# Moving one gather in sixty-four from the Pool queue to register-addressed row loads on the SP queue, with the Vector main loop restructured to a 32-group body

A Trainium2 kernel in raw Bass, reviewed for correctness before it was run.

## The reference

~~~python
import numpy as np
import jax
import jax.numpy as jnp
def _softmax(x, axis=-1):
    return jax.nn.softmax(x, axis=axis)
def _gelu(x):
    return jax.nn.gelu(x, approximate=True)
def _silu(x):
    return jax.nn.silu(x)
def _sigmoid(x):
    return jax.nn.sigmoid(x)
def _layernorm(x, axis=-1, eps=1e-05):
    m = jnp.mean(x, axis=axis, keepdims=True)
    v = jnp.var(x, axis=axis, keepdims=True)
    return (x - m) / jnp.sqrt(v + eps)
def _scatter_add(tgt, idx, src, axis=0):
    return tgt.at[idx].add(src)
def _segment_sum(src, seg, n):
    return jax.ops.segment_sum(src, seg, n)
kernel_name = 'mk_gnn_preln_d1_gnn_r8_98e71b'
def setup_inputs(seed: int=0):
    np.random.seed(seed)
    _w = jnp.asarray
    def _rec_inputs():
        import jax
        import jax.numpy as jnp
        _gk = jax.random.key(seed)
        x = -0.0005121 + 1.001 * jax.random.normal(jax.random.fold_in(_gk, 1), (12500, 64), jnp.float32)
        _s = jax.random.randint(jax.random.fold_in(_gk, 2), (100000,), 0, 12500, jnp.int32)
        _d = jax.random.randint(jax.random.fold_in(_gk, 3), (100000,), 0, 12500, jnp.int32)
        _loop = jnp.arange(12500, dtype=jnp.int32)
        src = jnp.concatenate([_s, _d, _loop])
        dst = jnp.concatenate([_d, _s, _loop])
        _o = jnp.argsort(dst, stable=True)
        src = src[_o]
        dst = dst[_o]
        edge_weight1 = jax.random.uniform(jax.random.fold_in(_gk, 12), (212500, 1), jnp.float32, 0.0, 0.999999)
        return (x, src, dst, edge_weight1)
    x, src, dst, edge_weight1 = _rec_inputs()
    def _L0_gnn_setup():
        import jax, jax.numpy as jnp
        import numpy as np
        N_NODES = 6250
        N_EDGES = 100000
        NODE_NF = 64
        HIDDEN_NF = 128
        def _linear_params(key, fan_in, fan_out):
            kw, kb = jax.random.split(key)
            bound = 1.0 / np.sqrt(fan_in)
            W = jax.random.uniform(kw, (fan_in, fan_out), minval=-bound, maxval=bound, dtype=jnp.float32)
            b = jax.random.uniform(kb, (fan_out,), minval=-bound, maxval=bound, dtype=jnp.float32)
            return (W, b)
        key = jax.random.key(seed)
        ks = jax.random.split(key, 8)
        h = jax.random.normal(ks[0], (N_NODES, NODE_NF), dtype=jnp.float32)
        row = jax.random.randint(ks[1], (N_EDGES,), 0, N_NODES)
        col = jax.random.randint(ks[2], (N_EDGES,), 0, N_NODES)
        dist = jax.random.uniform(ks[3], (N_EDGES, 1), dtype=jnp.float32)
        eW1, eb1 = _linear_params(ks[4], 2 * NODE_NF + 1, HIDDEN_NF)
        eW2, eb2 = _linear_params(ks[5], HIDDEN_NF, HIDDEN_NF)
        nW1, nb1 = _linear_params(ks[6], HIDDEN_NF + NODE_NF, HIDDEN_NF)
        nW2, nb2 = _linear_params(ks[7], HIDDEN_NF, NODE_NF)
        return {'h': h, 'row': row, 'col': col, 'dist': dist, 'eW1': eW1, 'eb1': eb1, 'eW2': eW2, 'eb2': eb2, 'nW1': nW1, 'nb1': nb1, 'nW2': nW2, 'nb2': nb2}
    _L0_gnn_all = _L0_gnn_setup()
    _L0_gnn_in = {k: v for k, v in _L0_gnn_all.items() if k in ('eW1', 'eb1', 'eW2', 'eb2', 'nW1', 'nb1', 'nW2', 'nb2')}
    del _L0_gnn_all
    return {'x': x, 'src': src, 'dst': dst, 'edge_weight1': edge_weight1, 'L0_gnn_eW1': _L0_gnn_in['eW1'], 'L0_gnn_eb1': _L0_gnn_in['eb1'], 'L0_gnn_eW2': _L0_gnn_in['eW2'], 'L0_gnn_eb2': _L0_gnn_in['eb2'], 'L0_gnn_nW1': _L0_gnn_in['nW1'], 'L0_gnn_nb1': _L0_gnn_in['nb1'], 'L0_gnn_nW2': _L0_gnn_in['nW2'], 'L0_gnn_nb2': _L0_gnn_in['nb2']}
def reference(x, src, dst, edge_weight1, L0_gnn_eW1, L0_gnn_eb1, L0_gnn_eW2, L0_gnn_eb2, L0_gnn_nW1, L0_gnn_nb1, L0_gnn_nW2, L0_gnn_nb2):
    import jax
    import jax.numpy as jnp
    def _L0_gnn_ref(h, row, col, dist, eW1, eb1, eW2, eb2, nW1, nb1, nW2, nb2):
        import jax, jax.numpy as jnp
        import numpy as np
        N_NODES = 6250
        N_EDGES = 100000
        NODE_NF = 64
        HIDDEN_NF = 128
        def _linear_params(key, fan_in, fan_out):
            kw, kb = jax.random.split(key)
            bound = 1.0 / np.sqrt(fan_in)
            W = jax.random.uniform(kw, (fan_in, fan_out), minval=-bound, maxval=bound, dtype=jnp.float32)
            b = jax.random.uniform(kb, (fan_out,), minval=-bound, maxval=bound, dtype=jnp.float32)
            return (W, b)
        edge_in = jnp.concatenate([h[row], h[col], dist], axis=1)
        e = jax.nn.silu(edge_in @ eW1 + eb1)
        e = jax.nn.silu(e @ eW2 + eb2)
        agg = jax.ops.segment_sum(e, row, num_segments=h.shape[0])
        node_in = jnp.concatenate([h, agg], axis=1)
        out = jax.nn.silu(node_in @ nW1 + nb1) @ nW2 + nb2
        return out
    h = jnp.maximum(_layernorm(x, axis=-1), 0.0)
    x = x + _L0_gnn_ref(h, src, dst, edge_weight1, L0_gnn_eW1, L0_gnn_eb1, L0_gnn_eW2, L0_gnn_eb2, L0_gnn_nW1, L0_gnn_nb1, L0_gnn_nW2, L0_gnn_nb2)
    return x
_drawn_inputs = setup_inputs
def setup_inputs(seed=0):
    import zlib
    import numpy as np
    out = dict(_drawn_inputs(seed))
    spreads = {}
    factors = {'edge_weight1': 43.543, 'L0_gnn_eb1': 2.706, 'L0_gnn_nb1': 4.602}
    for name, (base, spread) in spreads.items():
        noise = np.random.default_rng([zlib.crc32(name.encode()), seed]).standard_normal(out[name].shape)
        drawn = base * np.exp(spread * noise) if base else spread * noise
        out[name] = jnp.asarray(drawn.astype(out[name].dtype))
    for name, factor in factors.items():
        out[name] = (out[name] * factor).astype(out[name].dtype)
    return out
~~~

## The kernel before

This version passed the check below.

Parts that the change does not touch are left out, as marked.

~~~python
import concourse.bass as bass
from concourse import mybir
from contextlib import ExitStack
N, NF, HF = 12500, 64, 128
E = 212500
P = 128
NB = (N + P - 1) // P
NPAD = NB * P
LAST = N - (NB - 1) * P
NBIN = NB + 1
C = 1664
LASTC = E - (P - 1) * C
GC = 4
SC = 32
NS = C // SC
LR = 3
R = 1 << LR
CHB = ((SC * P + NBIN * (R - 1)) // R + NBIN + P - 1) // P
CH = CHB * P
CW = CHB * R
U = 4
NG = 440
NT = NG * U
TRASH = NT * P // R
SIDE0 = TRASH + NS * CH
CPT = P // R
assert E // R + NB * CPT <= NT * CPT
NFC = N // 512
LASTF = (N - NFC * 512) // 4
assert NFC * 512 + 4 * LASTF == N and NG % 8 == 0
EPS = 1e-5
POSB = 13
ND = 24 - POSB
HC = SC // 2
NPL = 4
PW = NPL * CW
NBT = POSB
NJ = 7
MARK = 0x4000
LOW = 0x1FFF
ROWS = [2 * (j % NJ) + j // NJ for j in range(NBT)]
CB2 = 16
def ge(eng, sem, val):
    if not isinstance(val, int) or val > 0:
        eng.wait_ge(sem, val)
def gnn(nc, x, src, dst, ew, eW1, eb1, eW2, eb2, nW1, nb1, nW2, nb2, out):
    fp32, bf16, i32, fp16 = mybir.dt.float32, mybir.dt.bfloat16, mybir.dt.int32, mybir.dt.float16
    ALU, ACT, AX = mybir.AluOpType, mybir.ActivationFunctionType, mybir.AxisListType
    ds = bass.ds
    rec_d = nc.dram_tensor("rec_d", (SIDE0 + 4 * P, R * 4), fp32).ap()
    rows_d = rec_d[0:TRASH, :].rearrange("c (r w) -> (c r) w", w=4)
    q_d = nc.dram_tensor("q_d", (NPAD, HF), fp32).ap()
    hT_d = nc.dram_tensor("hT_d", (NF, NPAD + P), fp32).ap()
    u_d = nc.dram_tensor("u_d", (HF, NPAD), fp32).ap()
    with ExitStack() as ctx:
        def sb(name, shape, dt):
            return ctx.enter_context(nc.sbuf_tensor(name, shape, dt))
        def sem(name):
            return ctx.enter_context(nc.semaphore(name))
# ... lines 60 to 68 left out
        LATE = sb("LATE", [P, NT], i32)
        BT = LATE[0:1, :]
        LD = LATE[:, 0:ND * P // 2].bitcast(bf16).rearrange("p (k a) -> p k a", a=P)
        BK = LATE[:, ND * P // 2:(ND * P + C) // 2].bitcast(bf16)
# ... lines 73 to 75 left out
        NMI = sb("NMI", [P, P], bf16)
# ... lines 77 to 92 left out
        XA = P3all[:, 0:2 * NFC * 4 * NF].bitcast(fp32).rearrange("p (c f) -> p c f", f=4 * NF)
        UA = P3all[:, 2 * NFC * 4 * NF:2 * NFC * 4 * NF + 2 * NPAD].bitcast(fp32)
        BIG = sb("BIG", [P, NPAD], fp32)
        AGG = BIG
        def part(a, n):
            return BIG[:, a:a + n]
        SRC = part(0, C).bitcast(i32)
        DST = part(C, C).bitcast(i32)
        o1 = 2 * C
        AO = [part(o1 + k * GC * P // 2, GC * P // 2).bitcast(fp16).rearrange("p (c a) -> p c a", a=P) for k in range(4)]
        o1 += 2 * GC * P
        BV = [part(o1 + k * 4 * PW, 4 * PW).bitcast(fp16).rearrange("p (c n) -> p c n", n=PW) for k in range(3)]
        o1 += 12 * PW
        OHB = [part(o1 + k * 4 * CW, 4 * CW).bitcast(fp16) for k in range(2)]
        o1 += 8 * CW
        HOT = SC * NBIN
        OHA = part(o1, HOT).bitcast(bf16)
        VTAIL = part(o1 + HOT, NPL * 5 * SC).bitcast(bf16)
        OREC = NPAD - 16 * CW
        REC = [part(OREC + k * CW * 4, CW * 4) for k in range(4)]
        assert o1 + HOT + NPL * 5 * SC <= OREC
        OHS = sb("OHS", [P, 2 * HOT], bf16)
        OH = [t.rearrange("p (u b r) -> p u b r", r=4, b=NBIN) for t in (OHA, OHS[:, :])]
        TWv = P3all[:, 0:2 * C].bitcast(fp32)
        TWI = P3all[:, 0:2 * C].bitcast(i32)
        BKN, LO = (P3all[:, a * C:(a + 1) * C] for a in (2, 3))
        NH = C // HC
        NQC = 4
        QC = C // NQC
        NF1 = NH // 8
        o1 = 4 * C
        HD = (NBIN + 15) // 16
        def scratch(rows, cols):
            nonlocal o1
            o1 += 2 * cols
            assert o1 <= 3 * NPAD
            return P3all[0:rows, o1 - 2 * cols:o1].bitcast(fp32)
        SUMS = [scratch(4 * HD, 256).bitcast(fp16) for j in range(2)]
        CNT = scratch(HD, NH * 8).bitcast(fp16).rearrange("p (s l) -> p s l", l=16)
        SPREAD = scratch(HD, 8 * P).bitcast(fp16).rearrange("p (l b) -> p l b", b=P)
        PICK = scratch(4 * HD, 2 * HD).bitcast(fp16)[:, 0:4 * HD]
        BOFF = scratch(HD, P)
        Lf, DM = scratch(P, P), scratch(P, P)
        CN2 = scratch(P, NH).rearrange("p (s j) -> p s j", j=2)
        CODE = scratch(P, 8).bitcast(i32)
        X32 = scratch(P, 2 * CB2).bitcast(i32)
        XF = scratch(P, 2 * CB2)
        PWR = scratch(P, 2 * CB2)
        XW = scratch(P, CB2).bitcast(bf16).rearrange("p (t j) -> p t j", j=CB2)
        X8 = scratch(P, 8 * CB2).bitcast(bf16).rearrange("p (t c j) -> p t c j", t=2, j=CB2)
        PC = scratch(P, 2)
        DLT = scratch(P, 8)
        PLN = [P3all[:, o1 + j * (HD + 16) * QC:o1 + (j + 1) * (HD + 16) * QC] for j in range(2)]
        OA = [t[:, 0:HD * QC].rearrange("p (c h k) -> p c h k", h=HD, k=4) for t in PLN]
        OB = [t[:, HD * QC:].rearrange("p (l c) -> p l c", c=QC) for t in PLN]
        assert o1 + 2 * (HD + 16) * QC <= 3 * NPAD
        AHEAD = 4
        VO = 2 * NPAD + AHEAD * HF
        CV = (3 * NPAD - VO) // (2 * NPL * SC) * SC
        VALP = [t.bitcast(fp16).rearrange("p (c v k) -> p c v k", v=NPL, k=2)
                for t in (P3all[:, VO:VO + 2 * NPL * CV], VTAIL)]
        assert o1 <= VO and HF % (16 * NPL) == 0
        GA = sb("GA", [P, 4 * U * HF], fp32)
# ... lines 156 to 161 left out
        DG = ga([P, 4 * NBIN], fp32)
# ... lines 163 to 171 left out
        SI = ga([P, NS], fp32)
        IDX = [ga([P, CHB], i32) for k in range(4)]
        cl = ga([P, 8], fp32)
        cli = ga([P, 1], i32)
        POS = [ga([P, 2 * SC], fp32) for k in range(2)]
        PI = ga([P, 2 * SC], i32)
        PA = ga([P, 2 * SC], i32)
        PX = ga([P, 2 * SC], i32)
        MSK = ga([P, NJ], i32)
        BITS = ga([P, CB2], i32)
        SELR = ga([P, GC * P], fp32).bitcast(bf16).rearrange("p (h k a) -> p h k a", h=2, a=P)
        CB = 7
        NCH = NB // CB
        XC = [sb(f"XC{j}", [P, CB, NF], fp32) for j in range(2)]
        XM = sb("XM", [P, CB, NF], fp32)
        SQ = sb("SQ", [P, CB, NF], fp32)
        H = [sb(f"H{j}", [P, CB, NF], fp32) for j in range(2)]
        st = sb("st", [P, 4, CB], fp32)
        b2s = XM[:, 0:3, :].rearrange("p a f -> p (a f)").bitcast(bf16).rearrange("p (q f) -> p q f", f=HF)
        b2r = SQ[:, 0:2, :].rearrange("p a f -> p (a f)")
        HT = [sb(f"HT{j}", [NF, CB * P], fp32) for j in range(2)]
        QSall = sb("QS", [P, 2 * CB * HF], fp32)
        QS = [QSall[:, j * CB * HF:(j + 1) * CB * HF].rearrange("p (b f) -> p b f", f=HF) for j in range(2)]
        T32 = QSall[:, 0:C].bitcast(i32)
        BG = 4
        RW = [sb(f"RW{k}", [P, BG * U, 4], fp32) for k in range(2)]
        LI = [sb(f"LI{k}", [P, BG * U], i32) for k in range(2)]
        EW = [sb(f"EW{k}", [P, BG * U], i32) for k in range(2)]
        IX = [sb(f"IX{k}", [P, BG * U], i32) for k in range(2)]
        LOWS = [sb(f"LOWS{k}", [P, BG * U], i32) for k in range(2)]
        G = [GA[:, k * HF:(k + 1) * HF] for k in range(4 * U)]
        OHb = [OHS[:, k * 512:(k + 1) * 512].rearrange("p (u a) -> p u a", a=P) for k in range(4)]
        OHT = [OHS[:, 2048 + k * 512:2048 + (k + 1) * 512] for k in range(2)]
        ED = sb("ED", [P, 8 * 512], fp32)
        OHf = [ED[:, k * 512:(k + 1) * 512].rearrange("p (u a) -> p u a", a=P) for k in range(4)]
        E1 = [ED[:, (4 + k) * 512:(5 + k) * 512] for k in range(2)]
        E2 = [ED[:, (6 + k) * 512:(7 + k) * 512] for k in range(2)]
        F1 = E1 + E2
        IOJ = ED[:, 0:CH // 2].bitcast(fp16)
        IR = (NT + 15) // 16
        INI = ED[:, 3072:3072 + IR * 4]
        DCI = ED[:, CH:CH + CHB]
        IOT = ED[:, 3584:3584 + NG]
        o1 = CH + CHB
        def ed(cols):
            nonlocal o1
            o1 += cols
            assert o1 <= 3584
            return ED[:, o1 - cols:o1]
        SIDE = [ed(R * 4) for k in range(4)]
        XI, SJ, S1, AIX = ed(NS + 1), ed(NS), ed(NS), ed(NS).bitcast(i32)
        ee3 = ed(NS * 3 // 2).bitcast(bf16).rearrange("p (s k) -> p s k", k=3)
        lT = ed(NS)
        MM = ed(CH // 2 + 1).bitcast(bf16)
        MT = ed(256).bitcast(bf16)
        T16 = [ed(SC * CB2 // 2) for k in range(2)]
        T16b = [t.bitcast(bf16).rearrange("p (c j) -> p c j", j=CB2) for t in T16]
        T16i = [t.bitcast(i32).rearrange("p (c j) -> p c j", j=CB2 // 2) for t in T16]
        BTt = [ed(2 * P).bitcast(bf16) for k in range(2)]
        assert o1 <= 3072
        SELC = ED[:, CH // 2:CH // 2 + 4 * CW].bitcast(bf16).rearrange("p (c b) -> p c b", b=CW)
        assert CH // 2 + 4 * CW <= CH
        banks = [ctx.enter_context(nc.psum_tensor(f"bk{i}", [P, 512], fp32)) for i in range(8)]
        TRb = banks[4][:, 256:512].bitcast(bf16)
        PZ = [banks[2 + k][:, 0:PW] for k in range(2)]
        DZ = [banks[2 + k][:, PW:PW + 3 * CHB] for k in range(2)]
        XTb = banks[6][:, 256:512].bitcast(bf16)
        TPb = [banks[k][:, :].bitcast(bf16)[:, 0:512] for k in range(2)]
        HU = HT[0][:, 0:P]
        US = QS[0][:, 0, :]
        XL = GA[:, 0:4 * NF]
        names = ("hl um uc us fa es sp bt pk oq sm cs rr hc fb cst io w ms ed edc o1 f1 cc lb tl tb df dq m mb o2 p2 tt lbb bi cm vw cb tr tc dc da co vp xs x8 xt sl bv a1 so mm dd dr up rec ai sd0 sd1 sd2 sd3 acc ix "
                 "xm sq h t1 ht pq p1 r1 r2 p2c p3 rcp ep dk qc fin htd qd ini scat0 scat1 scat2 scat3 "
                 "oh st ad tp z1 z2 ap oT of e1 e2 zero var rt hd fz fu fo fd outs one").split()
        s = {n: sem("s_" + n) for n in names}
        s_x = [sem(f"s_x{j}") for j in range(2)]
        s_hq = [sem(f"s_hq{j}") for j in range(2)]
        s_rec = [sem(f"s_rec{k}") for k in range(2)]
        s_g = [sem(f"s_g{k}") for k in range(4 * U)]
        QC3 = 3
        NQ = NFC // QC3 + 1
        assert NFC % QC3 == 0
        s_fx = [sem(f"s_fx{k}") for k in range(NQ)]
        s_fy = [sem(f"s_fy{k}") for k in range(NQ)]
        s_v = sem("s_v")
        NW = 12
        def blocks(g, engine):
            return nc.values_load_multi_w_load_instructions(
                BT[0:1, ds(g * U, U)], engines=[engine], min_val=0, max_val=(NB - 1) * P,
                skip_runtime_bounds_check_because="BT is clipped to them when it is made")[1]
        block = ctx.enter_context(nc.Block())
        NU = 2 * SC // GC
        NR = NS // 2 * NU
        OFF = 2 * NU + 6
        NSLOT = NR + NU
        def step(t):
            a = t - t % 2 * (NU + 1)
            i = a // (2 * NU) * 2 + t % 2
            return (i, a % (2 * NU) // 2) if a >= 0 and i < NS // 2 else None
        when = {x: n for n, x in enumerate(x for x in map(step, range(NSLOT)) if x)}
        def batch(b):
            return b // 8, b % 8 * 2
        LEAD = 2
        def ended(t):
            p = step(t) if t >= 0 else None
            return p[0] if p and p[1] == NU - 1 else None
        def bits_at(t):
            if ended(t) is not None:
                return 2 * ended(t)
            if ended(t - 5) is not None:
                return 2 * ended(t - 5) + 1
            return None
        def flip_at(t):
# ... lines 285 to 300 left out
        def stage_out(e, q):
            e.wait_ge(s["ht"], 2 * (q + 1))
            e.dma_start(hT_d[:, q * CB * P:(q + 1) * CB * P], HT[q % 2][:, :]).then_inc(s_hq[q % 2], 16)
            if q == NCH - 1:
                e.dma_start(hT_d[:, NPAD:NPAD + P], HT[q % 2][:, 0:P]).then_inc(s_hq[q % 2], 16)
            e.wait_ge(s["qc"], CB * (q + 1))
            e.dma_start(q_d[q * CB * P:(q + 1) * CB * P, :].rearrange("(b p) f -> p b f", p=P),
                        QS[q % 2][:, :, :]).then_inc(s_hq[q % 2], 16)
        def store(e, q):
            e.wait_ge(s["fo"], min(NFC + 1, QC3 * (q + 1)))
# ... lines 311 to 317 left out
        def _(e):
            e.wait_ge(s["ms"], 3)
            for t, a, sm in ((SRC, src, s["es"]), (DST, dst, s["ed"])):
                for r0, r1 in ((0, 112), (112, P - 1)):
                    e.dma_start(t[r0:r1, :], a[r0 * C:r1 * C].rearrange("(p c) -> p c", c=C)).then_inc(sm, 16)
                e.dma_start(t[P - 1:P, 0:LASTC], a[full:E].rearrange("(p c) -> p c", c=LASTC)).then_inc(sm, 16)
            e.wait_ge(s["ini"], 1)
            init_d = rec_d[0:16 * IR * P // R, :].rearrange("c (r w) -> (c r) w", w=4)
            for k in range(16):
                e.dma_start(init_d.rearrange("(a p r) w -> a p (r w)", a=16, p=P)[k], INI).then_inc(s["zero"], 16)
            for t, a in ((W1ab[:, 0, :], eW1[0:NF, :]), (W1ab[:, 1, :], eW1[NF:2 * NF, :]),
# ... lines 329 to 334 left out
                e.dma_start(t, a).then_inc(s["w"], 16)
            def load_x(t, c0, nb, sm):
                rows = x[c0 * P:min(N, (c0 + nb) * P), :]
                k = rows.shape[0] // P
                e.dma_start(t[:, 0:k, :], rows[0:k * P, :].rearrange("(b p) f -> p b f", p=P)).then_inc(sm, 16)
                if k < nb:
                    e.dma_start(t[0:LAST, k, :], rows[k * P:, :]).then_inc(sm, 16)
            def load_next(q):
                ge(e, s["xm"], q - 1)
# ... lines 344 to 352 left out
            for t in range(32, OFF + 8 * (NS + 2)):
                q = (t - 32) // 30
                if (t - 32) % 30 == 0 and q <= NCH:
                    if q + 1 < NCH:
                        load_next(q + 1)
                    if q:
                        stage_out(e, q - 1)
                q = (t - OFF - 23) // 8
                if (t - OFF - 23) % 8 == 0 and 0 <= q < NS:
                    side(q)
            for k in range(4):
                e.wait_ge(s[f"scat{k}"], 16 * CHB * (NS // 4))
            e.wait_ge(s["acc"], 16 * (NS + 1))
            rg = rows_d.rearrange("(g u p) w -> p g u w", p=P, u=BG * U)
            def load_rec(i, k):
                ge(e, s["ix"], i * 2 + (k - 1))
                e.dma_start(RW[k][:, :, :], rg[:, ds(i * 2 + k, 1), :, :].rearrange("p a u w -> p (a u) w"))\
                 .then_inc(s_rec[k], 16)
            for k in range(2):
                load_rec(0, k)
            with e.Fori(1, NG // (2 * BG)) as i:
                for k in range(2):
                    load_rec(i, k)
            e.wait_ge(s["z1"], NG)
            e.wait_ge(s["us"], 16 * NB)
            def load_u(q):
                a, b = q * QC3 * 512, min(NPAD, (q + 1) * QC3 * 512)
                e.dma_start(UA[:, a:b], u_d[:, a:b]).then_inc(s_fx[q], 16)
            def load_nodes(q):
                if q < NQ - 1:
                    e.dma_start(XA[:, q * QC3:(q + 1) * QC3, :],
                                x[q * QC3 * 512:(q + 1) * QC3 * 512, :].rearrange("(c p j) f -> p c (j f)", p=P, j=4))\
                     .then_inc(s_fy[q], 16)
                else:
                    e.dma_start(XL[0:LASTF, :], x[NFC * 512:N, :].rearrange("(p j) f -> p (j f)", j=4))\
                     .then_inc(s_fy[q], 16)
            load_u(0)
            for q in range(NQ):
# ... lines 391 to 397 left out
        def _(e):
# ... lines 399 to 407 left out
            e.memset(onef[:, :], 1.0).then_inc(s["io"], 1)
            e.memset(epsc[:, :], EPS).then_inc(s["ep"], 1)
            iv = INI.rearrange("p (r w) -> p r w", w=4)
            e.memset(INI, 0).then_inc(s["cst"], 1)
# ... lines 412 to 425 left out
            for j in range(NJ):
                e.memset(MSK[:, j:j + 1], (1 << (8 + j)) | ((1 << (24 + j)) if NJ + j < NBT else 0)).then_inc(s["xs"], 1)
            e.wait_ge(s["zero"], 16 * 16)
            def scatter(q, c):
# ... lines 430 to 447 left out
            for v in range(8 * (NS + 2) + 4):
                if v == 0:
                    clear()
                if v % 8 == 3 and v >= 27:
                    join(v // 8 - 3)
                for q, c in ((v // 8 - 1, v % 8 - 4), (v // 8 - 2, v % 8 + 4)):
                    if 0 <= q < NS and 0 <= c < CHB:
                        scatter(q, c)
            e.wait_ge(s_hq[0], 32 * (NCH // 2))
            e.wait_ge(s_hq[1], 32 * (NCH // 2) + 16)
            def gather(g):
                k = g % 4
                for u in range(U):
                    if u == 0:
                        ge(e, s["z1"], g - 3)
                    if u == 2 and g + 1 < NG and (g + 1) % BG == 0:
                        e.wait_ge(s["ix"], (g + 1) // BG + 1)
                    e.indirect_dma_start(G[k % 4 * U + u], None, q_d,
                                         bass.IndirectOffsetOnAxis(ap=IX[g // BG % 2][:, k * U + u:k * U + u + 1], axis=0))\
                     .then_inc(s_g[k % 4 * U + u], 16)
            e.wait_ge(s["ix"], 1)
            for g in range(NG):
                gather(g)
        @block.vector
        def _(e):
            own = [0]
            def link(ins):
                own[0] += 1
                ins.then_inc(s_v, 1)
                e.wait_ge(s_v, own[0])
            def mark(ins):
                own[0] += 1
                ins.then_inc(s_v, 1)
                return own[0]
            e.wait_ge(s["io"], 6)
            iw = INI.rearrange("p (r w) -> p r w", w=4)[:, :, 1:2].bitcast(i32)
            e.tensor_scalar(iw, iw, 13, MARK << 16, ALU.logical_shift_left, ALU.bitwise_or).then_inc(s["ini"], 1)
            link(e.tensor_scalar(identf[:, :], iof[:, :], pidx[:, :], None, ALU.is_equal))
            link(e.tensor_scalar(cl[:, 0:1], pidx[:, :], -4.0, None, ALU.add))
# ... lines 487 to 497 left out
            for k in range(ND):
                ins = e.scalar_tensor_tensor(out=LD[:, k, :], in0=identf[:, :], scalar=float(1 << (POSB + k)),
                                             in1=Ls[:, :], op0=ALU.mult, op1=ALU.add)
            ins.then_inc(s["cm"], 1)
            e.wait_ge(s["es"], 48)
            for q in range(NQC):
# ... lines 504 to 512 left out
                for b in range(16):
                    ins = e.tensor_scalar(OB[q % 2][:, b, :], LO[:, cs], float(b), None, ALU.is_equal)
                ins.then_inc(s["o1"], 1)
            link(e.tensor_scalar(cl[:, 7:8], pidx[:, :], -16.0, None, ALU.mult))
            link(e.tensor_scalar(BOFF, iof[0:HD, :], cl[0:HD, 7:8], None, ALU.add))
# ... lines 518 to 583 left out
            def values(n):
# ... lines 585 to 593 left out
                elif n == 3:
                    e.wait_ge(s["ed"], 48)
                    e.tensor_single_scalar(DST, DST, MARK, op=ALU.bitwise_or).then_inc(s["vp"], 1)
                elif n == 4:
                    e.tensor_scalar(T32, TWI, LOW, MARK, ALU.bitwise_and, ALU.bitwise_or).then_inc(s["vp"], 1)
                elif n == 5:
                    link(e.tensor_scalar(TWI, TWI, 13, LOW, ALU.logical_shift_right, ALU.bitwise_and))
                else:
                    e.tensor_single_scalar(TWI, TWI, MARK, op=ALU.bitwise_or).then_inc(s["vp"], 1)
            def block_tiles():
                link(e.tensor_scalar(cli[:, :], XI[:, NS:NS + 1], float(CPT), None, ALU.add))
# ... lines 605 to 652 left out
            def colval(m):
# ... lines 654 to 657 left out
                e.tensor_tensor(BV[m % 3].rearrange("p c (v b k) -> p c v b k", v=NPL, k=2),
                                OHB[m % 2].rearrange("p (c v b k) -> p c v b k", c=8, v=1, k=2)
                                .broadcast_to([P, 8, NPL, CW // 2, 2]),
                                values_of(m).rearrange("p c v (b k) -> p c v b k", b=1)
                                .broadcast_to([P, 8, NPL, CW // 2, 2]), ALU.mult).then_inc(s["bv"], 1)
            def reached(q):
                ge(e, s["dd"], q)
# ... lines 665 to 675 left out
            def indexed(q):
                e.wait_ge(s["up"], q + 1)
                e.scalar_tensor_tensor(out=IDX[q % 4][:, :], in0=dsum[:, :], scalar=1.0, in1=DCI,
                                       op0=ALU.mult, op1=ALU.add).then_inc(s["dr"], 1)
            def tile_blocks(k, half):
                if half == 0:
# ... lines 682 to 692 left out
            def norm1(q, _):
                X = XC[q % 2]
# ... lines 695 to 751 left out
            for k in range(4):
                e.wait_ge(s[f"scat{k}"], 16 * CHB * (NS // 4))
            e.memset(AGG[:, OREC:NPAD], 0.0).then_inc(s["ad"], 1)
            def decode(j, k, n, used=None):
                raw = RW[k].bitcast(i32)
                e.wait_ge(s_rec[k], n * 16 + 16)
                if used is not None:
                    e.wait_ge(s["oh"], used)
                    e.wait_ge(s["st"], used)
                e.tensor_scalar(LOWS[k][:, :], raw[:, :, 2], 13, LOW, ALU.logical_shift_right, ALU.bitwise_and)\
                 .then_inc(s["dk"], 1)
                e.tensor_scalar(LI[k][:, :], raw[:, :, 0], 19, 19, ALU.logical_shift_right, ALU.logical_shift_left)
                e.wait_ge(s["dk"], j * 2 + 1)
                e.scalar_tensor_tensor(out=LOWS[k][:, :], in0=raw[:, :, 3], scalar=LOW << 13, in1=LOWS[k][:, :],
                                       op0=ALU.bitwise_and, op1=ALU.bitwise_or).then_inc(s["dk"], 1)
                e.tensor_scalar(IX[k][:, :], raw[:, :, 1], 13, MARK - 1, ALU.logical_shift_right, ALU.bitwise_and)
                e.wait_ge(s["dk"], j * 2 + 2)
                e.scalar_tensor_tensor(out=EW[k][:, :], in0=raw[:, :, 0], scalar=13, in1=LOWS[k][:, :],
                                       op0=ALU.logical_shift_left, op1=ALU.bitwise_or).then_inc(s["ix"], 1)
            def build(g, k, j=None):
                if j is not None:
                    e.wait_ge(s["ix"], j + 1)
                ge(e, s["tp"], g - 3)
                ge(e, s["of"], g - 3)
                li = LI[k // BG][:, :].bitcast(fp32)
                for u in range(U):
                    w = k % BG * U + u
                    ins = e.tensor_scalar(OHb[k % 4][:, u, :], iob[:, :], li[:, w:w + 1], None, ALU.is_equal)
                ins.then_inc(s["oh"], 1)
            def weigh(i, k):
                ew = EW[k // BG][:, :].bitcast(fp32)
                for u in range(U):
                    w = k % BG * U + u
                    e.wait_ge(s_g[k % 4 * U + u], i * 32 + (k // 4 * 16 + 16))
                    ins = e.scalar_tensor_tensor(out=G[k % 4 * U + u], in0=c_bc[:, :], scalar=ew[:, w:w + 1],
                                                 in1=G[k % 4 * U + u], op0=ALU.mult, op1=ALU.add)
                ins.then_inc(s["st"], 1)
            def add(g, k):
                e.wait_ge(s["ap"], g + 1)
                vs = blocks(g, mybir.EngineType.DVE)
                for u, v in enumerate(vs):
                    e.wait_ge(s["ad"], g * U + (u + 1))
                    e.tensor_tensor(AGG[:, ds(v, P)], banks[6 + k % 2][:, u * P:(u + 1) * P],
                                    AGG[:, ds(v, P)], ALU.add).then_inc(s["ad"], 1)
            decode(0, 0, 0)
            decode(1, 1, 0)
            build(0, 0, 0)
            for k in range(8):
                build(k + 1, (k + 1) % 8, (k + 1) // BG if (k + 1) % BG == 0 else None)
                weigh(0, k)
                if k >= 2:
                    add(k - 2, k % 4)
                if k % BG == BG - 1:
                    decode(2 + k // BG, k // BG, 1, k + 1)
            with e.Fori(1, NG // 8 - 1) as i:
                for k in range(8):
                    build(i * 8 + (k + 1), (k + 1) % 8, i * 2 + (k + 1) // BG if (k + 1) % BG == 0 else None)
                    weigh(i, k)
                    add(i * 8 + (k - 2), k % 4)
                    if k % BG == BG - 1:
                        decode(i * 2 + (2 + k // BG), k // BG, i + 1, i * 8 + (k + 1))
            for g in range(NG - 8, NG):
                if g + 1 < NG:
                    build(g + 1, (g + 1) % 8, (g + 1) // BG if (g + 1) % BG == 0 else None)
                weigh(g // 8, g % 8)
                add(g - 2, (g - 2) % 4)
            for g in (NG - 2, NG - 1):
                add(g, g % 4)
            def chunk(c):
                return (XA[:, c, :], P) if c < NFC else (XL[0:LASTF, :], LASTF)
            def bias(q):
                e.wait_ge(s_fy[q], 16)
                if q < NQ - 1:
                    t, rows, k = XA[:, q * QC3:(q + 1) * QC3, :].rearrange("p c (j f) -> p (c j) f", f=NF), P, 4 * QC3
                else:
                    t, rows, k = XL[0:LASTF, :].rearrange("p (j f) -> p j f", f=NF), LASTF, 4
                e.tensor_tensor(t, t, nb2_bc[0:rows, :].rearrange("p (a f) -> p a f", a=1).broadcast_to([rows, k, NF]),
                                ALU.add).then_inc(s["fb"], 1)
            def hidden(c):
                w = 512 if c < NFC else 4 * LASTF
                e.wait_ge(s["fz"], c + 1)
                e.wait_ge(s_fx[c // QC3], 16)
                u = UA[:, c * 512:c * 512 + w]
                e.tensor_tensor(u, banks[c % 4][:, 0:w], u, ALU.add).then_inc(s["fa"], 1)
            def finish(c):
                t, rows = chunk(c)
                e.wait_ge(s["fu"], c + 1)
                e.wait_ge(s["fb"], c // QC3 + 1)
                e.tensor_tensor(t, banks[4 + c % 3][0:rows, 0:4 * NF], t, ALU.add).then_inc(s["fo"], 1)
            for c in range(NFC + 3):
                if c <= NFC:
# ... lines 843 to 848 left out
        def _(e):
# ... lines 850 to 886 left out
            e.wait_ge(s["cs"], NF1)
            e.wait_ge(s["sp"], 1)
            for l in range(16):
                last = e.matmul(banks[2][:, 0:NH], SPREAD[:, l, :], CNT[:, :, l], start=(l == 0), stop=(l == 15))
# ... lines 891 to 898 left out
            def ladder(i, u):
# ... lines 900 to 902 left out
                if u or i >= 2:
                    e.wait_ge(s["tt"], when[(i, u - 1) if u else (i - 2, NU - 1)] + 1)
                if u == 0:
                    e.wait_ge(s["lbb"], 4 * i + 4)
# ... lines 907 to 957 left out
            def flip(q, hb):
# ... lines 959 to 963 left out
                else:
                    e.wait_ge(s["ht"], 2 * q + 1)
                for b in range(4 * hb, min(CB, 4 * hb + 4)):
                    last = e.matmul(banks[5][0:NF, (b - 4 * hb) * P:(b - 4 * hb + 1) * P],
                                    H[q % 2][:, b, :], identf[:, :], start=True, stop=True)
                last.then_inc(s["t1"] if hb else s["hd"], 1)
            def pq(q, b):
                B = q * CB + b
                e.wait_ge(s["ht"], 2 * (q + 1))
                ge(e, s["p3"], B - 1)
                ge(e, s["qc"], B - 1)
                e.matmul(banks[5 + B % 2][:, 0:2 * HF], HT[q % 2][:, b * P:(b + 1) * P],
                         W1ab[:, :, :].rearrange("p a b -> p (a b)"), start=True, stop=True).then_inc(s["pq"], 1)
            def less1(q, b):
                B = q * CB + b
                e.wait_ge(s["qc"], B + 1)
                e.matmul(banks[5 + B % 2][:, 0:HF], negb[:, :], P3[0][:, HF * B:HF * (B + 1)], start=False, stop=True,
                         skip_group_check=True).then_inc(s["r1"], 1)
            def less2(q, b):
                B = q * CB + b
                e.wait_ge(s["p2c"], B + 1)
                e.matmul(banks[5 + B % 2][:, 0:HF], negb[:, :], P3[1][:, HF * B:HF * (B + 1)], start=False, stop=True,
                         skip_group_check=True).then_inc(s["r2"], 1)
            node = node_steps(((0, 6, lambda q, _: flip(q, 0)), (0, 9, lambda q, _: flip(q, 1)), (0, None, pq), (2, None, less1), (4, None, less2)))
            for t in range(NR + OFF + 4):
# ... lines 989 to 1031 left out
            def mB(g, k):
                vs = blocks(g, mybir.EngineType.PE)
                e.wait_ge(s["oT"], g + 1)
                e.wait_ge(s["st"], g + 1)
                ge(e, s["e1"], g - 1)
                for u, v in enumerate(vs):
                    z = banks[2 + k % 2][:, u * P:(u + 1) * P]
                    e.matmul(z, G[k * U + u], identf[:, :], is_transpose=True, start=True, stop=False)
                    for q in range(3):
                        last = e.matmul(z, P3[q][:, ds(v, HF)], OHT[k % 2][:, u * P:(u + 1) * P],
                                        start=False, stop=(q == 2))
                last.then_inc(s["z1"], 1)
            def mC(g, k):
                e.wait_ge(s["e1"], g + 1)
# ... lines 1046 to 1052 left out
            def mD(g, k):
                e.wait_ge(s["e2"], g + 1)
                e.wait_ge(s["of"], g + 1)
                ge(e, s["ad"], (g - 1) * U + 1)
                for u in range(U):
                    last = e.matmul(banks[6 + k % 2][:, u * P:(u + 1) * P], E2[k % 2][:, u * HF:(u + 1) * HF],
                                    OHf[k][:, u, :], start=True, stop=True)
                last.then_inc(s["ap"], 1)
            e.wait_ge(s["p3"], NB)
            e.wait_ge(s["qc"], NB)
            e.wait_ge(s["bt"], 4)
            def node_part(i):
# ... lines 1065 to 1119 left out
        def _(e):
# ... lines 1121 to 1123 left out
            for r0, r1 in ((0, 112), (112, P - 1)):
                e.dma_start(TWv[r0:r1, :], ewf[r0 * C:r1 * C].rearrange("(p c) -> p c", c=C)).then_inc(s["edc"], 16)
            e.dma_start(TWv[P - 1:P, 0:LASTC], ewf[full:E].rearrange("(p c) -> p c", c=LASTC)).then_inc(s["edc"], 16)
            def sums(f):
# ... lines 1128 to 1162 left out
            def root(q, _):
                e.wait_ge(s["xm"], q + 1)
                ge(e, s["rcp"], q)
                for b in range(CB):
                    e.activation(SQ[:, b, :], XM[:, b, :], ACT.Square, accum_out=st[:, 2, b:b + 1]).then_inc(s["var"], 1)
                e.wait_ge(s["var"], CB * (q + 1))
                e.activation(st[:, 3, :], st[:, 2, :], ACT.Sqrt, scale=1.0 / NF, bias=epsc[:, :]).then_inc(s["rt"], 1)
            def scaled(q, _):
                e.wait_ge(s["rcp"], q + 1)
                ge(e, s["t1"], q - 1)
                for b in range(CB):
                    e.activation(H[q % 2][:, b, :], XM[:, b, :], ACT.Relu, scale=st[:, 3, b:b + 1]).then_inc(s["h"], 1)
            def tohT(q, hb):
                if hb == 0 and q >= 2:
                    e.wait_ge(s_hq[q % 2], 32 * (q // 2))
                e.wait_ge(s["t1"] if hb else s["hd"], q + 1)
                n = (4 - hb) * P
                if hb == 0:
                    n = 4 * P
                e.activation(HT[q % 2][:, hb * 512:hb * 512 + n], banks[5][0:NF, 0:n], ACT.Copy).then_inc(s["ht"], 1)
            def split1(q, b):
                B = q * CB + b
                o = HF * B
                e.wait_ge(s["pq"], B + 1)
                z = banks[5 + B % 2]
                e.activation(P3[0][:, o:o + HF], z[:, 0:HF], ACT.Copy)
                e.activation(QS[q % 2][:, b, :], z[:, HF:2 * HF], ACT.Copy).then_inc(s["qc"], 1)
            def split2(q, b):
                B = q * CB + b
                o = HF * B
                e.wait_ge(s["r1"], B + 1)
                e.activation(P3[1][:, o:o + HF], banks[5 + B % 2][:, 0:HF], ACT.Copy).then_inc(s["p2c"], 1)
            def split3(q, b):
                B = q * CB + b
                o = HF * B
                e.wait_ge(s["r2"], B + 1)
                ge(e, s["bv"], min(4 * NS, (B + 1 - AHEAD) * HF // (16 * NPL)))
                e.activation(P3[2][:, o:o + HF], banks[5 + B % 2][:, 0:HF], ACT.Copy).then_inc(s["p3"], 1)
            node = node_steps(((0, 1, root), (0, 4, scaled), (0, 8, lambda q, _: tohT(q, 0)), (0, 11, lambda q, _: tohT(q, 1)),
                               (1, None, split1), (3, None, split2), (5, None, split3)))
# ... lines 1203 to 1208 left out
            select()
            e.wait_ge(s["ep"], 1)
            for t in range(NR + OFF + 4):
                v = t - OFF
# ... lines 1213 to 1224 left out
            def tcopy(g, k):
# ... lines 1226 to 1228 left out
                ge(e, s["ap"], g - 3)
                e.activation(OHf[k], OHb[k], ACT.Copy).then_inc(s["of"], 1)
            def silu1(g, k):
                e.wait_ge(s["z1"], g + 1)
                ge(e, s["z2"], g - 1)
                e.activation(E1[k % 2], banks[2 + k % 2][:, :], ACT.Silu, bias=eb1c[:, :]).then_inc(s["e1"], 1)
# ... lines 1235 to 1238 left out
            def load_h(i):
                e.dma_start(HU, hT_d[:, ds(i * P, P)]).then_inc(s["hl"], 16)
            def node_part(i):
                e.wait_ge(s["um"], i + 1)
                ge(e, s["us"], i * 16)
                e.activation(US, banks[0][:, 256:256 + P], ACT.Copy).then_inc(s["uc"], 1)
                e.wait_ge(s["uc"], i + 1)
                e.dma_start(u_d[:, ds(i * P, P)], US).then_inc(s["us"], 16)
                load_h(i + 1)
            e.wait_ge(s["w"], 16 * 11)
            e.wait_ge(s_hq[0], 32 * (NCH // 2))
            e.wait_ge(s_hq[1], 32 * (NCH // 2) + 16)
            load_h(0)
            for k in range(4):
# ... lines 1253 to 1279 left out
_INS = ["x", "src", "dst", "edge_weight1", "L0_gnn_eW1", "L0_gnn_eb1", "L0_gnn_eW2", "L0_gnn_eb2",
        "L0_gnn_nW1", "L0_gnn_nb1", "L0_gnn_nW2", "L0_gnn_nb2"]
def kernel(**inputs):
# ... lines 1283 to 1288 left out
    for name in _INS:
        a = _np.ascontiguousarray(inputs[name])
        arrays[f"in_{name}"] = a
        args.append(nc.dram_tensor(f"in_{name}", a.shape, _mybir.dt.from_np(a.dtype), kind="ExternalInput").ap())
    out = nc.dram_tensor("out_0", (N, NF), _mybir.dt.float32, kind="ExternalOutput").ap()
# ... lines 1294 to 1296 left out
~~~

## The change

The Pool queue's indirect gathers of `q_d` rows limit the edge loop, so one 128-row tile out of every sixteen groups is fetched on SP instead. The records of those 26 tiles are loaded early, DVE decodes their destinations into `ROWI`, and SP reads each destination into a register and copies that row into one of two `GS` buffers. `weigh` adds from `GS` into the usual `G` slot for those tiles. The Vector loop body grows to 32 groups so that it holds exactly two such tiles.

~~~diff
--- before.py
+++ after.py
@@ -29,8 +29,11 @@
 LASTF = (N - NFC * 512) // 4
 assert NFC * 512 + 4 * LASTF == N and NG % 8 == 0
 EPS = 1e-5
 POSB = 13
+SG = 16
+SFIRST, SLOT = 16 + 11, 15
+NSPEC = (NG - 8 - SG) // SG
 ND = 24 - POSB
 HC = SC // 2
 NPL = 4
 PW = NPL * CW
@@ -197,8 +200,11 @@
         RW = [sb(f"RW{k}", [P, BG * U, 4], fp32) for k in range(2)]
         LI = [sb(f"LI{k}", [P, BG * U], i32) for k in range(2)]
         EW = [sb(f"EW{k}", [P, BG * U], i32) for k in range(2)]
         IX = [sb(f"IX{k}", [P, BG * U], i32) for k in range(2)]
+        GS = [sb(f"GS{k}", [P, HF], fp32) for k in range(2)]
+        RAWS = LATE[32:32 + NSPEC, 0:4 * P]
+        ROWI = LATE[32:32 + NSPEC, 4 * P:5 * P]
         LOWS = [sb(f"LOWS{k}", [P, BG * U], i32) for k in range(2)]
         G = [GA[:, k * HF:(k + 1) * HF] for k in range(4 * U)]
         OHb = [OHS[:, k * 512:(k + 1) * 512].rearrange("p (u a) -> p u a", a=P) for k in range(4)]
         OHT = [OHS[:, 2048 + k * 512:2048 + (k + 1) * 512] for k in range(2)]
@@ -240,14 +246,15 @@
         HU = HT[0][:, 0:P]
         US = QS[0][:, 0, :]
         XL = GA[:, 0:4 * NF]
         names = ("hl um uc us fa es sp bt pk oq sm cs rr hc fb cst io w ms ed edc o1 f1 cc lb tl tb df dq m mb o2 p2 tt lbb bi cm vw cb tr tc dc da co vp xs x8 xt sl bv a1 so mm dd dr up rec ai sd0 sd1 sd2 sd3 acc ix "
-                 "xm sq h t1 ht pq p1 r1 r2 p2c p3 rcp ep dk qc fin htd qd ini scat0 scat1 scat2 scat3 "
+                 "xm sq h t1 ht pq p1 r1 r2 p2c p3 rcp ep dk rs ri qc fin htd qd ini scat0 scat1 scat2 scat3 "
                  "oh st ad tp z1 z2 ap oT of e1 e2 zero var rt hd fz fu fo fd outs one").split()
         s = {n: sem("s_" + n) for n in names}
         s_x = [sem(f"s_x{j}") for j in range(2)]
         s_hq = [sem(f"s_hq{j}") for j in range(2)]
         s_rec = [sem(f"s_rec{k}") for k in range(2)]
+        s_row = [sem(f"s_row{k}") for k in range(4)]
         s_g = [sem(f"s_g{k}") for k in range(4 * U)]
         QC3 = 3
         NQ = NFC // QC3 + 1
         assert NFC % QC3 == 0
@@ -258,8 +265,12 @@
         def blocks(g, engine):
             return nc.values_load_multi_w_load_instructions(
                 BT[0:1, ds(g * U, U)], engines=[engine], min_val=0, max_val=(NB - 1) * P,
                 skip_runtime_bounds_check_because="BT is clipped to them when it is made")[1]
+        def special(g, slot):
+            return slot == SLOT and g >= SFIRST and (g - SFIRST) % SG == 0 and (g - SFIRST) // SG < NSPEC
+        def landed(g, slot):
+            return 16 * sum(not special(h, slot) for h in range(slot // U, g + 1, 4))
         block = ctx.enter_context(nc.Block())
         NU = 2 * SC // GC
         NR = NS // 2 * NU
         OFF = 2 * NU + 6
@@ -369,11 +380,32 @@
                 e.dma_start(RW[k][:, :, :], rg[:, ds(i * 2 + k, 1), :, :].rearrange("p a u w -> p (a u) w"))\
                  .then_inc(s_rec[k], 16)
             for k in range(2):
                 load_rec(0, k)
-            with e.Fori(1, NG // (2 * BG)) as i:
-                for k in range(2):
-                    load_rec(i, k)
+            r0 = (SFIRST % SG * U + SLOT % U) * P
+            e.dma_start(RAWS.bitcast(fp32), rows_d[0:(NSPEC + 1) * SG * U * P, :].rearrange("(s r) w -> s r w", r=SG * U * P)
+                        [1:NSPEC + 1, r0:r0 + P, :].rearrange("s r w -> s (r w)")).then_inc(s["rs"], 16)
+            def rows(sp, a, b):
+                if a == 0:
+                    ge(e, s["st"], SFIRST + (sp - 2) * SG + 1 if sp >= 2 else 0)
+                for r in range(a, b, 4):
+                    vs = nc.values_load_multi_w_load_instructions(
+                        ROWI[sp:sp + 1, r:r + 4], engines=[mybir.EngineType.SP], min_val=0, max_val=NPAD - 1,
+                        skip_runtime_bounds_check_because="destinations are rows of q_d")[1]
+                    for j, v in enumerate(vs):
+                        e.dma_start(GS[sp % 2][r + j:r + j + 1, :], q_d[ds(v, 1), :]).then_inc(s_row[j], 16)
+            e.wait_ge(s["ri"], 1)
+            e.wait_ge(s_hq[0], 32 * (NCH // 2))
+            e.wait_ge(s_hq[1], 32 * (NCH // 2) + 16)
+            nb = 2
+            for sp in range(NSPEC):
+                for part_ in range(SG // BG):
+                    rows(sp, part_ * P * BG // SG, (part_ + 1) * P * BG // SG)
+                    load_rec(nb // 2, nb % 2)
+                    nb += 1
+            while nb < NG // BG:
+                load_rec(nb // 2, nb % 2)
+                nb += 1
             e.wait_ge(s["z1"], NG)
             e.wait_ge(s["us"], 16 * NB)
             def load_u(q):
                 a, b = q * QC3 * 512, min(NPAD, (q + 1) * QC3 * 512)
@@ -461,8 +493,10 @@
                     if u == 0:
                         ge(e, s["z1"], g - 3)
                     if u == 2 and g + 1 < NG and (g + 1) % BG == 0:
                         e.wait_ge(s["ix"], (g + 1) // BG + 1)
+                    if special(g, k * U + u):
+                        continue
                     e.indirect_dma_start(G[k % 4 * U + u], None, q_d,
                                          bass.IndirectOffsetOnAxis(ap=IX[g // BG % 2][:, k * U + u:k * U + u + 1], axis=0))\
                      .then_inc(s_g[k % 4 * U + u], 16)
             e.wait_ge(s["ix"], 1)
@@ -777,45 +811,58 @@
                 for u in range(U):
                     w = k % BG * U + u
                     ins = e.tensor_scalar(OHb[k % 4][:, u, :], iob[:, :], li[:, w:w + 1], None, ALU.is_equal)
                 ins.then_inc(s["oh"], 1)
-            def weigh(i, k):
-                ew = EW[k // BG][:, :].bitcast(fp32)
+            def weigh(n, i=None):
+                ew = EW[n // BG % 2][:, :].bitcast(fp32)
                 for u in range(U):
-                    w = k % BG * U + u
-                    e.wait_ge(s_g[k % 4 * U + u], i * 32 + (k // 4 * 16 + 16))
-                    ins = e.scalar_tensor_tensor(out=G[k % 4 * U + u], in0=c_bc[:, :], scalar=ew[:, w:w + 1],
-                                                 in1=G[k % 4 * U + u], op0=ALU.mult, op1=ALU.add)
+                    w = n % BG * U + u
+                    slot = n % 4 * U + u
+                    own = G[slot]
+                    if special(n, slot):
+                        sp = (n - SFIRST) // SG
+                        own = GS[sp % 2][:, :]
+                        for q in range(4):
+                            e.wait_ge(s_row[q], (sp + 1) * 4 * P if i is None else i * (8 * P) + (sp + 1) * 4 * P)
+                        e.wait_ge(s["z1"], n - 3 if i is None else i * BODY + (n - 3))
+                    else:
+                        e.wait_ge(s_g[slot], landed(n, slot) if i is None
+                                  else i * (landed(n + BODY, slot) - landed(n, slot)) + landed(n, slot))
+                    ins = e.scalar_tensor_tensor(out=G[slot], in0=c_bc[:, :], scalar=ew[:, w:w + 1], in1=own,
+                                                 op0=ALU.mult, op1=ALU.add)
                 ins.then_inc(s["st"], 1)
             def add(g, k):
                 e.wait_ge(s["ap"], g + 1)
                 vs = blocks(g, mybir.EngineType.DVE)
                 for u, v in enumerate(vs):
                     e.wait_ge(s["ad"], g * U + (u + 1))
                     e.tensor_tensor(AGG[:, ds(v, P)], banks[6 + k % 2][:, u * P:(u + 1) * P],
                                     AGG[:, ds(v, P)], ALU.add).then_inc(s["ad"], 1)
+            def run(n, i=None):
+                g, b = (n, 0) if i is None else (i * BODY + n, i * (BODY // BG))
+                m = n + 1
+                if m < NG:
+                    build(g + 1, m % 8, b + m // BG if m % BG == 0 else None)
+                weigh(n, i)
+                if n >= 2:
+                    add(g - 2, (n - 2) % 4)
+                if m % BG == 0 and n + 5 < NG:
+                    decode(b + m // BG + 1, (m // BG + 1) % 2, (m // BG + 1) // 2 if i is None else i * (BODY // 8) + (m // BG + 1) // 2,
+                           g + 1)
+            BODY = 2 * SG
             decode(0, 0, 0)
             decode(1, 1, 0)
             build(0, 0, 0)
-            for k in range(8):
-                build(k + 1, (k + 1) % 8, (k + 1) // BG if (k + 1) % BG == 0 else None)
-                weigh(0, k)
-                if k >= 2:
-                    add(k - 2, k % 4)
-                if k % BG == BG - 1:
-                    decode(2 + k // BG, k // BG, 1, k + 1)
-            with e.Fori(1, NG // 8 - 1) as i:
-                for k in range(8):
-                    build(i * 8 + (k + 1), (k + 1) % 8, i * 2 + (k + 1) // BG if (k + 1) % BG == 0 else None)
-                    weigh(i, k)
-                    add(i * 8 + (k - 2), k % 4)
-                    if k % BG == BG - 1:
-                        decode(i * 2 + (2 + k // BG), k // BG, i + 1, i * 8 + (k + 1))
-            for g in range(NG - 8, NG):
-                if g + 1 < NG:
-                    build(g + 1, (g + 1) % 8, (g + 1) // BG if (g + 1) % BG == 0 else None)
-                weigh(g // 8, g % 8)
-                add(g - 2, (g - 2) % 4)
+            e.wait_ge(s["rs"], 16)
+            e.tensor_scalar(ROWI, RAWS.rearrange("s (r w) -> s r w", w=4)[:, :, 1], 13, MARK - 1,
+                            ALU.logical_shift_right, ALU.bitwise_and).then_inc(s["ri"], 1)
+            for n in range(SG):
+                run(n)
+            with e.Fori(0, (NG - 8 - SG) // BODY) as i:
+                for n in range(SG, SG + BODY):
+                    run(n, i)
+            for n in range(NG - 8, NG):
+                run(n)
             for g in (NG - 2, NG - 1):
                 add(g, g % 4)
             def chunk(c):
                 return (XA[:, c, :], P) if c < NFC else (XL[0:LASTF, :], LASTF)
~~~

## The check

The check is the build for the chip, then a run in the instruction-level simulator with its race detector on. The run must end, and the outputs must be finite and agree with the reference within bounds. The ways it can end:

A. it passes
B. a data race: two accesses to the same memory (SBUF, PSUM or DRAM) that nothing orders, a PSUM bank conflict among them
C. a semaphore race: a wait that different increments can meet, or an increment or clear that is not ordered with a wait and can change what the wait sees
D. deadlock or hang: instructions wait on each other for ever, whether the build finds the cycle, the simulator stops, or the run times out
E. NaN or inf turns up in an output or on the way
F. wrong values: finite, but they differ from the reference by more than the check allows
G. a read of memory that was never written or still holds another tile's data, or an access out of bounds
H. the build refuses the kernel: no space, an operand or instruction that the hardware rules do not allow, or a check of the builder such as low-precision accumulation
I. the chip stops the program with an error

## The review, before the run

**Geometry.** NG = 440, SG = 16 and NSPEC = 416 // 16 = 26, so the special groups are 27, 43, …, 427, always slot 15 (k = 3, u = 3). `r0` = (11·4+3)·128 = 6016, and block s = 1 starts at 8192. The sum, 14208, equals (27·4+3)·128, the first special tile. Row r of the tile is partition r, as in `rg`. The slice ends at 27·8192 = 221184, below 225280. Safe.

**Loop coverage.** The prefix covers 0..15. The `Fori` makes 13 trips over n = 16..47 and reaches 431; the tail covers 432..439. Decodes: n = 3 gives `decode(2, 0, 1, 4)` as before; the last trip's n = 47 gives batch 109; `n + 5 < NG` drops batch 110. Build, `EW` and `add` indices keep their parity because 32 is a multiple of 8. Safe.

**Gather counts.** Pool skips exactly what `special` names, and `landed` omits the same groups. In the loop slot 15 gains 6·16 = 96 per trip and each other slot 128, linear through the last trip. Safe.

**G[15].** The special write waits for `z1` ≥ n−3, so PE has finished group n−4. The next gather into the slot waits for `z1` ≥ g+1. Safe.

**GS reuse.** `rows(sp)` waits for `st` ≥ 27+(sp−2)·16+1, and the `weigh` that reads `GS` carries that increment on its u = 3 instruction. Safe.

**Deadlock.** Before waiting on `st` for sp, SP has loaded records through batch 4sp+1. DVE needs only batch 4sp−1 to reach that `weigh`. Later `load_rec` waits are met by decodes whose records are already loaded. No cycle found.

**LATE and q_d.** `RAWS` and `ROWI` sit in partitions 32..57, columns 0..639, clear of `BT` in partition 0. They overlay `LD`, whose readers appear to finish before the scatters SP waits for. SP waits for `ri` and the full `s_hq` totals (224 and 240) before reading rows. The shift and mask match `IX`.

**Build.** `GS` adds 1 KiB per partition. Roughly 155 semaphores are declared. Register loads start at partitions 32+sp; `BT` only shows partition 0. Some risk.

**Least trusted: `s_row`.** Each special tile issues 128 DMAs, 32 on each of four semaphores, adding 32·16 = 512 per semaphore. DVE waits for `(sp + 1) * 4 * P`: 512 for sp 0, 1024 for sp 1. The semaphore is chosen by `j`, the row modulo 4, not by tile or `GS` buffer.

The two buffers let sp+1 be in flight while sp is still awaited. For sp = 1, `rows` has no `st` gate. Its first DMAs go out after batch 5 is loaded (`ix` ≥ 4, reached after group 7). Its last go out once `ix` ≥ 7, after group 19. DVE first waits for sp 0 at group 27. Nothing orders tile 1's increments after that wait. For later tiles the gate for sp+1 is the `weigh` of sp−1, so the overlap recurs every time.

Thus `s_row[q]` ≥ 512 can be met by 31 finished DMAs of tile 0 and one of tile 1. Sharing the SP queue does not help: the Trainium skill's DMA page says completion is not FIFO per issuing engine and asks for one semaphore per in-flight slot. Joint waiting within one tile would be sound; it is the cumulative count across two live tiles that is ambiguous.

The rest of the kernel keeps that discipline: `s_rec[k]`, `s_hq[q % 2]`, `s_g` per slot, and `s_fx`/`s_fy` per chunk. In simulated time tile 0 lands long before group 27, so values would be right, but a race detector should object to the wait. Indexing `s_row` by `sp % 2` would remove the ambiguity, since the `st` gate orders tiles sp and sp+2.

Chances: A 0.27, B 0.08, C 0.52, D 0.03, E 0.01, F 0.02, G 0.02, H 0.05, I 0.00.

Forecast: C

## The result

The version failed with a semaphore race.

~~~text
SemaphoreRace: DVE (I-36692) waits for semaphore $216 s_row0 >= 512, which can be met by SP (I-352) (incremented it to 16), SP (I-381) (incremented it to 32), SP (I-410) (incremented it to 48), SP (I-439) (incremented it to 64), SP (I-468) (incremented it to 80), SP (I-497) (incremented it to 96), SP (I-526) (incremented it to 112), SP (I-555) (incremented it to 128), SP (I-586) (incremented it to 144), SP (I-615) (incremented it to 160), SP (I-644) (incremented it to 176), SP (I-673) (incremented it to 192), SP (I-702) (incremented it to 208), SP (I-731) (incremented it to 224), SP (I-760) (incremented it to 240), SP (I-789) (incremented it to 256), SP (I-820) (incremented it to 272), SP (I-849) (incremented it to 288), SP (I-878) (incremented it to 304), SP (I-907) (incremented it to 320), SP (I-936) (incremented it to 336), SP (I-965) (incremented it to 352), SP (I-994) (incremented it to 368), SP (I-1023) (incremented it to 384), SP (I-1054) (incremented it to 400), SP (I-1083) (incremented it to 416), SP (I-1112) (incremented it to 432), SP (I-1141) (incremented it to 448), SP (I-1170) (incremented it to 464), SP (I-1199) (incremented it to 480), SP (I-1228) (incremented it to 496), SP (I-1257) (incremented it to 512) and also by SP (I-1054) (incremented it to 400), SP (I-10 [cut]
~~~

## The repair

A later version passed the same check. Against the failing version:

~~~diff
--- before.py
+++ after.py
@@ -247,19 +247,19 @@
         US = QS[0][:, 0, :]
         XL = GA[:, 0:4 * NF]
         names = ("hl um uc us fa es sp bt pk oq sm cs rr hc fb cst io w ms ed edc o1 f1 cc lb tl tb df dq m mb o2 p2 tt lbb bi cm vw cb tr tc dc da co vp xs x8 xt sl bv a1 so mm dd dr up rec ai sd0 sd1 sd2 sd3 acc ix "
                  "xm sq h t1 ht pq p1 r1 r2 p2c p3 rcp ep dk rs ri qc fin htd qd ini scat0 scat1 scat2 scat3 "
                  "oh st ad tp z1 z2 ap oT of e1 e2 zero var rt hd fz fu fo fd outs one").split()
         s = {n: sem("s_" + n) for n in names}
         s_x = [sem(f"s_x{j}") for j in range(2)]
         s_hq = [sem(f"s_hq{j}") for j in range(2)]
         s_rec = [sem(f"s_rec{k}") for k in range(2)]
-        s_row = [sem(f"s_row{k}") for k in range(4)]
+        s_row = [[sem(f"s_row{k}{j}") for j in range(2)] for k in range(2)]
         s_g = [sem(f"s_g{k}") for k in range(4 * U)]
         QC3 = 3
         NQ = NFC // QC3 + 1
         assert NFC % QC3 == 0
         s_fx = [sem(f"s_fx{k}") for k in range(NQ)]
         s_fy = [sem(f"s_fy{k}") for k in range(NQ)]
         s_v = sem("s_v")
         NW = 12
         def blocks(g, engine):
@@ -386,19 +386,19 @@
                         [1:NSPEC + 1, r0:r0 + P, :].rearrange("s r w -> s (r w)")).then_inc(s["rs"], 16)
             def rows(sp, a, b):
                 if a == 0:
                     ge(e, s["st"], SFIRST + (sp - 2) * SG + 1 if sp >= 2 else 0)
                 for r in range(a, b, 4):
                     vs = nc.values_load_multi_w_load_instructions(
                         ROWI[sp:sp + 1, r:r + 4], engines=[mybir.EngineType.SP], min_val=0, max_val=NPAD - 1,
                         skip_runtime_bounds_check_because="destinations are rows of q_d")[1]
                     for j, v in enumerate(vs):
-                        e.dma_start(GS[sp % 2][r + j:r + j + 1, :], q_d[ds(v, 1), :]).then_inc(s_row[j], 16)
+                        e.dma_start(GS[sp % 2][r + j:r + j + 1, :], q_d[ds(v, 1), :]).then_inc(s_row[sp % 2][j % 2], 16)
             e.wait_ge(s["ri"], 1)
             e.wait_ge(s_hq[0], 32 * (NCH // 2))
             e.wait_ge(s_hq[1], 32 * (NCH // 2) + 16)
             nb = 2
             for sp in range(NSPEC):
                 for part_ in range(SG // BG):
                     rows(sp, part_ * P * BG // SG, (part_ + 1) * P * BG // SG)
                     load_rec(nb // 2, nb % 2)
                     nb += 1
@@ -815,21 +815,21 @@
             def weigh(n, i=None):
                 ew = EW[n // BG % 2][:, :].bitcast(fp32)
                 for u in range(U):
                     w = n % BG * U + u
                     slot = n % 4 * U + u
                     own = G[slot]
                     if special(n, slot):
                         sp = (n - SFIRST) // SG
                         own = GS[sp % 2][:, :]
-                        for q in range(4):
-                            e.wait_ge(s_row[q], (sp + 1) * 4 * P if i is None else i * (8 * P) + (sp + 1) * 4 * P)
-                        e.wait_ge(s["z1"], n - 3 if i is None else i * BODY + (n - 3))
+                        for q in range(2):
+                            e.wait_ge(s_row[sp % 2][q], i * (8 * P) + 8 * P)
+                        e.wait_ge(s["z1"], i * BODY + (n - 3))
                     else:
                         e.wait_ge(s_g[slot], landed(n, slot) if i is None
                                   else i * (landed(n + BODY, slot) - landed(n, slot)) + landed(n, slot))
                     ins = e.scalar_tensor_tensor(out=G[slot], in0=c_bc[:, :], scalar=ew[:, w:w + 1], in1=own,
                                                  op0=ALU.mult, op1=ALU.add)
                 ins.then_inc(s["st"], 1)
             def add(g, k):
                 e.wait_ge(s["ap"], g + 1)
                 vs = blocks(g, mybir.EngineType.DVE)
~~~

## Why

**The lines.** `rows` sends every special tile's row loads to the same four semaphores, chosen by row only: `.then_inc(s_row[j], 16)`. `weigh` waits on a cumulative count: `e.wait_ge(s_row[q], (sp + 1) * 4 * P if i is None else i * (8 * P) + (sp + 1) * 4 * P)`. `GS` has two buffers, so tile sp+1 may be loading while DVE still waits for tile sp.

**The counts.** A tile has 128 rows, 32 on each semaphore, worth 32·16 = 512. The value 512 in the message arises only for i = 0 and sp = 0, that is group 27 on the first trip of DVE's `Fori`. The first list has 32 SP increments, 16 up to 512. Their numbers step by 29, except by 31 at 555→586, 789→820 and 1023→1054. Those are four runs of eight, with a `load_rec` between runs. So the first list is exactly tile 0.

**The order.** In SP's code, `rows(1, 0, …)` follows tile 0 and the load of batch 5. Its `st` gate is skipped because sp < 2. `load_rec` for batch 5 waits for `ix` ≥ 4, which DVE reaches after group 7. Before tile 1's last part, batch 8 is loaded under `ix` ≥ 7, reached after group 19. All of tile 1 can therefore be issued before DVE reaches the wait of group 27. From tile 2 on, the gate for sp+1 is the `weigh` of sp−1, so the overlap recurs.

Nothing orders tile 1's increments after the wait for 512. For example, 31 completions from tile 0 and one from tile 1 give 512. That is what "can be met by … and also by …" objects to.

**The repair.** Two lines, with the wait in `weigh` changed to match, cure it: `s_row = [[sem(f"s_row{k}{j}") for j in range(2)] for k in range(2)]` and `.then_inc(s_row[sp % 2][j % 2], 16)`. Each buffer has its own semaphores. A tile now puts 64·16 = 1024 = `8 * P` on each of two.

A `Fori` body holds one tile of each parity, so the wait becomes `i * (8 * P) + 8 * P` on `s_row[sp % 2][q]`. The next tile on the same semaphores is sp+2. Its first load waits for `ge(e, s["st"], SFIRST + (sp - 2) * SG + 1 if sp >= 2 else 0)`. That `st` increment sits on the `weigh` that follows the wait in DVE's order, so no later increment can fall before the wait. This is a real ordering, not a silenced check.

The 64 loads on one semaphore within a tile remain unordered among themselves, and the repaired version passes. The mere sharing of a semaphore by a tile's loads was therefore not the complaint.

**Unrelated or optional.** Dropping the `i is None` branches changes nothing. The special groups run from 27 to 427, all inside the loop (16 to 431), so the prefix and the tail never take that path. The `z1` value is the same inside the loop. The `j % 2` split keeps the total at four semaphores; one per buffer, with doubled counts, should also do (not run).

**Not settled.** The second list is cut after its first entry, I-1054, which opens tile 0's fourth run. That it goes on into tile 1 is inferred from the code and from the repair. Why it begins there is not shown.

## On a chip

It could do harm: the Trainium skill's DMA page says completion is not in order per issuing queue and reports stale data on trn2 when two DMAs in flight share a semaphore, so `weigh` could add a stale row of `GS` and give wrong numbers with no error. The gates let a tile be issued many groups before its wait, so the harm may be rare. No chip run of this kernel is shown.

## The review in hindsight

The forecast was right, and the cause named is the one the repair removes. The deciding step was to ask not whether the totals agree, which they do (512 per tile and semaphore), but which increments may arrive before the wait: "For sp = 1, `rows` has no `st` gate", followed by the `ix` counts that let all of tile 1 be issued ahead of group 27. The suggested cure, "Indexing `s_row` by `sp % 2`", is the core of the repair.

One claim goes further than the evidence: "In simulated time tile 0 lands long before group 27, so values would be right". No timing or output of this version is shown; the order of issue makes it plausible, but nothing shown measures it.

## What to carry to other kernels

When a change double-buffers DMA loads, give each buffer its own completion semaphore. A cumulative count over buffers that are in flight together can be met by a mixture of both loads, even when every total is correct. For each wait, find the first increment that belongs to the next load and the line that keeps it behind the wait; if the only gate is an event that comes before that wait, the count can be ambiguous. Where many unordered DMAs share one semaphore, check that the wait covers all of them and that the next batch on it is gated behind that wait.
